# A change to a kernel

A Trainium2 kernel in raw Bass. Each change is traced through the code before it is run; then its result is given, and at the end why.

## The inputs

From the reference program:

~~~python
kernel_name = 'mk_vit_tower_cls_d2_tok_img768_r4_a4e19a'
~~~

The reference program's inputs, by name, type and shape:

~~~text
x: float32 [16, 3, 128, 128]
cls_tok: float32 [1, 1, 192]
L0_tok_ln1_g: float32 [768]
L0_tok_ln1_b: float32 [768]
L0_tok_W: float32 [768, 192]
L0_tok_b: float32 [192]
L0_tok_ln2_g: float32 [192]
L0_tok_ln2_b: float32 [192]
L0_attn_Wq: float32 [192, 192]
L0_attn_Wk: float32 [192, 192]
L0_attn_Wv: float32 [192, 192]
L0_attn_Wo: float32 [192, 192]
L0_ffn_attn_q: float32 [4, 192, 768]
L0_ffn_attn_k: float32 [4, 192, 768]
L0_ffn_attn_v: float32 [4, 192, 768]
L0_ffn_attn_o: float32 [4, 768, 192]
L0_ffn_ffn_wi: float32 [4, 192, 768]
L0_ffn_ffn_wo: float32 [4, 768, 192]
L0_ffn_ln1: float32 [4, 192]
L0_ffn_ln2: float32 [4, 192]
L0_ffn_ln_f: float32 [192]
L0_ffn_rel_emb: float32 [32, 12]
L0_ffn_gate_w: float32 [2, 192, 8]
L0_ffn_moe_w1: float32 [2, 8, 192, 768]
L0_ffn_moe_w2: float32 [2, 8, 768, 192]
L1_attn_sc_token: float32 [1, 196, 192]
L1_attn_W_qkv: float32 [192, 576]
L1_attn_W_proj: float32 [192, 192]
L1_attn_b_proj: float32 [192]
L1_ffn_w_fc_sh: float32 [192, 192]
L1_ffn_w_proj_sh: float32 [192, 192]
L1_ffn_w1: float32 [8, 192, 192]
L1_ffn_w2: float32 [8, 192, 192]
L1_ffn_router_w: float32 [8, 192]
L1_ffn_balance_bias: float32 [8]
~~~

## The kernel

This version passes the check below. Parts that the changes do not touch are left out, as marked.

~~~python
import numpy as np
import concourse.bass as bass
from concourse import mybir
from contextlib import ExitStack
F32 = mybir.dt.float32
U32 = mybir.dt.uint32
ALU = mybir.AluOpType
ACT = mybir.ActivationFunctionType
AX = mybir.AxisListType
ds = bass.ds
IMAGES, SIDE, PATCH, COLORS = 16, 8, 16, 3
D, DP = 192, 96
N = SIDE * SIDE + 1
GI = 4
G = IMAGES // GI
T = GI * N
HEADS, DH, DK = 12, 16, 64
F = 768
FC = F // 128
E = 8
SC = 196
SCH = SC // 2
HB = 6
NBUCKETS, MAX_DISTANCE = 32, 128
def bucket_one_hot():
    rel = np.arange(N - 1, -N, -1)
    nb, exact = NBUCKETS // 2, NBUCKETS // 4
    n = np.abs(rel)
    scale = np.float32(np.log(MAX_DISTANCE / exact))
    large = exact + (np.log(np.maximum(n, 1).astype(np.float32) / np.float32(exact)) / scale
                     * np.float32(nb - exact)).astype(np.int32)
    bucket = (rel > 0) * nb + np.where(n < exact, n, np.minimum(large, nb - 1))
    return (np.arange(NBUCKETS)[:, None] == bucket[None, :]).astype(np.float32)
class Count:
    LEAD = 4
    def __init__(self, sem, per):
        self.sem, self.per = sem, per
    def at(self, step, n):
        return (step + self.LEAD) * self.per + n
def vit_tower(nc, a, out):
    ctx = ExitStack()
    with ctx:
        def sb(name, shape, dt=F32):
            return ctx.enter_context(nc.sbuf_tensor(name, shape, dt))
        def ps(name, shape):
            return ctx.enter_context(nc.psum_tensor(name, shape, F32))
        counts = {}
        def count(name, engine, per=1):
            c = Count(ctx.enter_context(nc.semaphore(name)), per)
            counts.setdefault(engine, []).append(c)
            return c
        def sem(name):
            return ctx.enter_context(nc.semaphore(name))
        hT = sb("hT", [DP, 2, IMAGES * N])
        uT = sb("uT", [DP, 2, IMAGES * N])
# ... lines 56 to 73 left out
        P = sb("P", [128, GI, HEADS * N])
        PT = sb("PT", [128, 2, HEADS * N])
        hid = sb("hid", [128, 2, FC, T])
        sqg = sb("sqg", [DP, 2, T])
        sq1 = sb("sq1", [DP, 2, T])
        rn = sb("rn", [DP, T])
        biasq = sb("biasq", [N, HEADS * N])
        ident = sb("ident", [128, 128])
        ones = sb("ones", [DP, DP])
        eps5 = sb("eps5", [128, 1])
# ... lines 84 to 101 left out
        def part(p, *shape):
            n = int(np.prod(shape))
            x = moe[0:p, at[0]:at[0] + n]
            at[0] += n
            assert at[0] <= E * (2 * F + FC * D)
            names = "abcd"[:len(shape)]
            return x.rearrange(f"p ({' '.join(names)}) -> p {' '.join(names)}",
                               **dict(zip(names, shape))) if len(shape) > 1 else x
        X = part(128, COLORS * PATCH, SIDE * PATCH)
# ... lines 111 to 125 left out
        onehot = part(NBUCKETS, 2 * N - 1)
        rel = part(NBUCKETS, HEADS)
        tq = part(DP, 2, 3 * 128)
        tk = part(DP, 2, 3 * 128)
        tv = part(DP, 2, D)
        to = part(DP, 2, D)
        tmask = part(N, N)
        at[0] = 0
        lq = part(DP, 2, 3 * 128)
        lk = part(DP, 2, 3 * 128)
        lv = part(DP, 2, D)
        lp = part(DP, 2, D)
        scT = part(DP, 2, SC)
        ksc = part(128, 4, 3, SC)
        vsc = part(SCH, 2, D)
        bpr = part(DP, 2)
        PL = part(N, 2, HEADS, N + SC)
        PTo = part(128, HEADS, N)
        PTs = part(SCH, HEADS, 2, N)
        m_up = wq, wk, wv, wi
        fup = part(DP, E + 1, 2, D)
        fdn = part(DP, E + 1, 2, D)
        rtr = part(DP, 2, E)
        q3 = qT[:, 0:3, :]
        kz = hid[:, :, :, :].rearrange("p a (b j) t -> p (a b) j t", b=2)
        va = v[:, :, 0:4 * 64].rearrange("p i (a x) -> p i a x", a=4)
        yc = kT[0:N, 3:5, 0:D]
        cT = xn2
        xg = xn1
        pq = ps("pq", [128, 4, 512])
        pa = [pq[:, 0, :], pq[:, 1, :]]
        pb = [pq[:, 2, :], pq[:, 3, :]]
        py = ps("py", [128, 2, 512])
        pnc = ps("pnc", [128, 2, 512])
        pn, pc = pnc[:, 0, :], pnc[:, 1, :]
        pv_taylor = [pq[0:N, 2 * b:2 * b + 2, :].rearrange("p b x -> p (b x)") for b in range(2)]
        pv_shared = pnc[0:N, :, :].rearrange("p b x -> p (b x)")
        ctx_at = 256
        JOBS = [("q", j) for j in range(FC)] + [("k", j) for j in range(FC)]
        JOBS += [("v", i, s) for i in range(GI) for s in range(2)]
        JOBS += [("s", i, s) for i in range(GI) for s in range(2)]
        for i in range(GI):
            JOBS += [("pt", i, 0), ("pt", i, 1)]
            if i:
                JOBS += [("pv", i - 1)]
        JOBS += [("pv", GI - 1), ("o", 0), ("o", 1)]
        def place(h, starts):
            return h % starts * (HEADS // starts) + h // starts
        def by_dve(job):
            return job[0] in "so" or (job[0] == "pt" and job[2] == 1)
        NJ = len(JOBS)
        NJD = sum(by_dve(j) for j in JOBS)
        job_at = {j: k for k, j in enumerate(JOBS)}
        A2 = job_at[("pt", 0, 0)]
        assert A2 % 2 == 0 and (NJ - A2) % 4 == 2
        def bank(k):
            return pq[:, (k - A2) % 4, :] if k >= A2 else pa[k % 2]
        s_const = sem("s_const")
        s_c2 = sem("s_c2")
        s_held = sem("s_held")
        s_in = sem("s_in")
        s_tw = sem("s_tw")
        s_aw = sem("s_aw")
        s_lw = sem("s_lw")
        s_out = sem("s_out")
        l_mean = count("l_mean", "tensor")
        l_xc = count("l_xc", "vector")
        l_sq = count("l_sq", "gpsimd")
        l_var = count("l_var", "tensor")
        l_sd = count("l_sd", "scalar")
        l_inv = count("l_inv", "vector")
        l_done = count("l_done", "vector")
        t_st = sem("t_st")
        t_sd = sem("t_sd")
        t_rs = sem("t_rs")
        t_dch = sem("t_dch")
        t_xn = count("t_xn", "vector")
        t_tr = count("t_tr", "tensor", 2)
        t_ev = count("t_ev", "scalar", 6)
        t_y = count("t_y", "tensor")
        t_ych = count("t_ych", "vector", 4)
        t_ysd = count("t_ysd", "scalar")
        t_yn = count("t_yn", "vector")
        t_yt = count("t_yt", "tensor")
        t_h = count("t_h", "vector")
        t_cls = sem("t_cls")
        t_bias = sem("t_bias")
        t_bev = sem("t_bev")
        a_xg = count("a_xg", "vector")
        a_qk = count("a_qk", "tensor", 6)
        a_qkv = count("a_qkv", "scalar", 6 + GI)
        a_v = count("a_v", "tensor", GI)
# ... lines 218 to 229 left out
        w_m = sem("w_m")
        n_sq = count("n_sq", "gpsimd", 2)
        n_ms = count("n_ms", "tensor", 2)
        n_sd = count("n_sd", "scalar", 2)
# ... lines 234 to 243 left out
        p_inv = count("p_inv", "vector", GI)
        p_nrm = count("p_nrm", "gpsimd", GI)
        y_done = count("y_done", "tensor")
        y_used = count("y_used", "vector")
# ... lines 248 to 295 left out
        def credits(eng, name):
            for c in counts.get(name, []):
                eng.sem_inc(c.sem, c.LEAD * c.per)
        def wait(eng, c, step, n):
            eng.wait_ge(c.sem, c.at(step, n))
        def grp(x, g):
            return x[:, :, ds(g * T, T)]
        def over(x, n):
            return x.unsqueeze(1).broadcast_to([x.shape[0], n, x.shape[1]])
        def norms_before1(t):
            return n_ms.at(0, 0) + (t * 2 - 1 if not (isinstance(t, int) and t == 0) else 0)
        def norms_before2(t):
            return n_ms.at(0, 0) + t * 2 + 2
# ... lines 309 to 326 left out
        def _(sp):
# ... lines 328 to 352 left out
            def row(name, i):
                return a[name][ds(i, 1), :, :].rearrange("l (c p) n -> p (l c) n", c=2)
            def row128(name, i):
                return a[name][ds(i, 1), :, :].rearrange("l (j p) n -> p (l j) n", p=128)
# ... lines 357 to 391 left out
            for g in range(G):
                wait(sp, r_res, g, 1)
                for c in range(2):
                    sp.dma_start(out[c * DP:(c + 1) * DP, g * T:(g + 1) * T], hT[:, c, g * T:(g + 1) * T]).then_inc(s_out, 16)
            sp.wait_ge(s_out, 16 * 2 * G)
        TW = 16 * 14
        CONSTS = 21
        LW = 16 * (4 + 4 + 2 + 2 * E + 1)
        @block.gpsimd
        def _(pool):
            credits(pool, "gpsimd")
            for w in (tq, tk):
                pool.memset(w, 0.0).then_inc(s_const, 1)
            pool.memset(onec[:, :], 1.0).then_inc(s_const, 1)
            pool.memset(slots[:, :], 0.0).then_inc(s_const, 1)
            pool.memset(P[:, :, :], 0.0).then_inc(s_const, 1)
            pool.memset(PT[:, :, :], 0.0).then_inc(s_const, 1)
            pool.memset(ones[:, :], 1.0 / D).then_inc(s_const, 1)
            pool.memset(eps5[:, :], 1e-5).then_inc(s_const, 1)
            pool.memset(eps6[:, :], 1e-6).then_inc(s_const, 1)
            pool.memset(ident[:, :], 0.0).then_inc(s_const, 1)
            pool.memset(sel[:, :, :], 0.0).then_inc(s_const, 1)
            pool.memset(tmask, 0.5).then_inc(s_const, 1)
            pool.memset(v[:, :, :], 1.0).then_inc(s_const, 1)
            pool.iota(iot[:, :, :], [[0, GI], [1, E]], base=0, channel_multiplier=0,
                      allow_small_or_imprecise_dtypes=True).then_inc(s_const, 1)
            pool.wait_ge(s_const, 14)
            for s in range(4):
                pool.memset(slots[32 * s:32 * s + 32, s:s + 1], 1.0).then_inc(s_const, 1)
            pool.wait_ge(s_const, 18)
            pool.affine_select(out=ident[:, :], in_=ident[:, :], compare_op=ALU.not_equal, fill=1.0,
                               base=0, pattern=[[-1, 128]], channel_multiplier=1).then_inc(s_const, 1)
            pool.affine_select(out=sel[:, :, :], in_=sel[:, :, :], compare_op=ALU.not_equal, fill=1.0,
                               base=0, pattern=[[-1, E], [0, 128]], channel_multiplier=1).then_inc(s_const, 1)
            pool.affine_select(out=tmask, in_=tmask, compare_op=ALU.is_gt, fill=1.0,
                               base=0, pattern=[[-1, N]], channel_multiplier=1).then_inc(s_const, 1)
            def ln_block(k):
                with pool.Fori(0, G) as g:
                    wait(pool, l_xc, k * G + g, 1)
                    pool.tensor_tensor(sqg[:, :, :], xg[:, :, :], xg[:, :, :], ALU.mult).then_inc(l_sq.sem, 1)
            ln_block(0)
            ln_block(1)
            def n1(t):
                wait(pool, y_used, t - G, 1)
                pool.wait_ge(n_ms.sem, norms_before1(t))
                u = grp(uT, t % G)
                pool.tensor_tensor(sq1[:, :, :], u, u, ALU.mult).then_inc(n_sq.sem, 1)
            def a2(t, g):
                pass
            def a1n2(layer, t, tb, gb, kind):
                if tb is not None:
                    wait(pool, j_dve, tb, NJD)
                    pool.wait_ge(n_ms.sem, norms_before2(tb))
                    pool.tensor_tensor(sqg[:, :, :], grp(uT, gb), grp(uT, gb), ALU.mult).then_inc(n_sq.sem, 1)
                if t is not None and tb is not None:
                    n1(t + 1)
                if t is not None:
                    def norm(i):
                        wait(pool, p_inv, t, i + 1)
                        pi = P[0:N, i, :].rearrange("p (h k) -> p h k", h=HEADS)
                        pool.tensor_tensor(pi, pi, sm[:, i, :].unsqueeze(2).broadcast_to([N, HEADS, N]),
                                           ALU.mult).then_inc(p_nrm.sem, 1)
                    for i in range(GI):
                        norm(i)
            def b(kind, pair, layer, t, m, g, ta):
                pass
            wait(pool, l_done, 2 * G - 1, 1)
            t5_layers(pool, n1, a2, a1n2, b)
            with pool.Fori(0, G) as g:
                wait(pool, y_used, 4 * G - 1, 1)
                wait(pool, f_ms, g - 1, 1)
                pool.tensor_tensor(sqg[:, :, :], grp(uT, g), grp(uT, g), ALU.mult).then_inc(f_sq.sem, 1)
            wait(pool, y_done, 4 * G - 1, 1)
            for w in (lq, lk, PTo):
                pool.memset(w, 0.0).then_inc(s_c2, 1)
            ln_block(2)
            ln_block(3)
            with pool.Fori(0, G) as g:
                for e in range(E + 1):
                    hb = hid[0:DP, e % 2, 0:2, :]
                    h2 = hid[0:DP, e % 2, 2:4, :]
                    if e == 0:
                        wait(pool, r_act, g, 2)
                        wait(pool, r_dn, g - 1, E + 1)
                        pool.tensor_tensor(h2, hb, hb, ALU.mult).then_inc(r_sqr.sem, 1)
                    else:
                        wait(pool, r_mul, g, e)
                        pool.tensor_tensor(h2, hb, h2, ALU.mult).then_inc(r_sqr.sem, 1)
        @block.scalar
        def _(act):
            credits(act, "scalar")
            act.wait_ge(s_const, CONSTS)
            act.wait_ge(t_st, SIDE)
            act.activation(rs1, mv1[:, :, 1], ACT.Sqrt, bias=eps5[:, :]).then_inc(t_sd, 1)
            act.wait_ge(s_tw, TW)
            with act.Fori(0, SIDE // 2) as it:
                for par in range(2):
                    w = it * 2 + par
                    for half in range(2):
                        wait(act, t_tr, w, half + 1)
                        if half == 0:
                            wait(act, t_y, w - 2, 1)
                        for c in range(COLORS):
                            act.activation(xt[:, par, half * 3 + c, :], pa[half][:, c * 128:(c + 1) * 128],
                                           ACT.Identity, scale=gb1[:, 0, half, c:c + 1],
                                           bias=gb1[:, 1, half, c:c + 1]).then_inc(t_ev.sem, 1)
                    wait(act, t_ych, w, 3)
                    act.activation(rs2[:, par:par + 1], mv2[:, par, 1:2], ACT.Sqrt, bias=eps5[:, :]).then_inc(t_ysd.sem, 1)
            def ln_block(k):
                with act.Fori(0, G) as g:
                    wait(act, l_var, k * G + g, 1)
                    act.activation(rn[:, :], pn[0:DP, 0:T], ACT.Sqrt, bias=eps5[0:DP, :]).then_inc(l_sd.sem, 1)
            ln_block(0)
            with act.Fori(0, G) as g:
                for j in range(6):
                    wait(act, a_qk, g, j + 1)
                    if j == 0:
                        wait(act, a_s, g - 1, GI)
                    if j < 3:
                        last = act.activation(q3[:, j, :], pa[j % 2][:, 0:T], ACT.Copy)
                    else:
                        for s in range(4):
                            last = act.activation(kz[:, s, j - 3, :], pa[j % 2][:, 0:T], ACT.Copy, scale=slots[:, s:s + 1])
                    last.then_inc(a_qkv.sem, 1)
                for i in range(GI):
                    wait(act, a_v, g, i + 1)
                    act.activation(va[0:N, i, :, 0:3 * DH], pb[i % 2][0:N, 0:D].rearrange("p (a x) -> p a x", a=4),
                                   ACT.Copy).then_inc(a_qkv.sem, 1)
                for i in range(GI):
                    wait(act, a_s, g, i + 1)
                    act.activation(P[0:N, i, :].rearrange("p (b x) -> p b x", b=4), pq[0:N, :, 0:3 * N], ACT.Square,
                                   scale=0.25, bias=onec[0:N, :]).then_inc(a_sqr.sem, 1)
                for i in range(GI):
                    wait(act, a_yt, g, i + 1)
                    act.activation(cT[:, :, i * N:(i + 1) * N], pc[0:DP, 0:2 * N].rearrange("p (c n) -> p c n", c=2),
                                   ACT.Copy).then_inc(a_ct.sem, 1)
            ln_block(1)
            def n1(t):
                act.wait_ge(n_ms.sem, norms_before1(t) + 1)
                act.activation(rn[:, :], pn[0:DP, 0:T], ACT.Sqrt, bias=eps6[0:DP, :]).then_inc(n_sd.sem, 1)
            def empty(t, job, dst, src, **kw):
                wait(act, j_full, t, job_at[job] + 1)
                act.activation(dst, src, ACT.Copy).then_inc(j_act.sem, 1)
            def a2(t, g):
                for k in range(A2, NJ):
                    job = JOBS[k]
                    if by_dve(job):
                        continue
                    i = job[1]
                    if job[0] == "pt":
                        empty(t, job, PT[0:N, i % 2, 0:HB * N], bank(k)[0:N, 0:HB * N])
                    else:
                        empty(t, job, ctxT[:, :, i * N:(i + 1) * N],
                              bank(k)[:, 0:HB * N].rearrange("p (j n) -> p j n", j=FC))
            def relus(t, ks, kind, m):
                for k in ks:
                    if k == 0:
                        wait(act, y_done, t - 1, 1)
                    wait(act, u_full[kind], m, k + 1)
                    act.activation(hid[:, 0, k, :], pb[k % 2][:, 0:T], ACT.Relu).then_inc(h_act[kind].sem, 1)
            def a1n2(layer, t, tb, gb, kind):
                if t is not None:
# ... lines 554 to 556 left out
                if tb is not None:
                    act.wait_ge(n_ms.sem, norms_before2(tb) + 1)
                    act.activation(rn[:, :], pn[0:DP, 0:T], ACT.Sqrt, bias=eps6[0:DP, :]).then_inc(n_sd.sem, 1)
                if t is not None:
                    for i in range(GI):
# ... lines 562 to 564 left out
            def b(kind, pair, layer, t, m, g, ta):
# ... lines 566 to 572 left out
                if kind == 1:
                    wait(act, g_ch, m, 7)
                    act.activation(gw[:, :, 1:2], gw[:, :, 0:1], ACT.Exp).then_inc(g_exp.sem, 1)
                    for e in range(1, E + 1):
                        if e >= 2:
                            wait(act, d_done, m, e - 1)
                        for k in range(FC):
                            wait(act, u_full[1], m, e * FC + k + 1)
                            act.activation(hid[:, e % 2, k, :], pb[k % 2][:, 0:T], ACT.Gelu).then_inc(h_act[1].sem, 1)
            def exp(t, i):
                wait(act, p_sub, t, i + 1)
                act.activation(P[0:N, i, :], P[0:N, i, :], ACT.Exp).then_inc(p_exp.sem, 1)
            def a1n2_first(layer, t, tb, gb, kind):
                a1n2(layer, t, tb, gb, kind)
                if tb is None:
                    for i in range(GI):
                        exp(t, i)
            t5_layers(act, n1, a2, a1n2_first, b)
            with act.Fori(0, G) as g:
                wait(act, f_ms, g, 1)
                wait(act, f_res, g - 1, 1)
                act.activation(rn[:, :], pn[0:DP, 0:T], ACT.Sqrt, bias=eps6[0:DP, :]).then_inc(f_sd.sem, 1)
            ln_block(2)
            for j in range(3):
# ... lines 597 to 615 left out
                def exps(i, s):
                    wait(act, b_mx, g, HB * i + s + 1)
                    if s == 0:
                        wait(act, b_pt, g, HB * max(0, i - 1))
                    for h in (2 * s, 2 * s + 1):
                        last = act.activation(PL[:, i % 2, h, :], pq[0:N, h % 4, 0:N + SC], ACT.Exp, bias=mx[:, i, h:h + 1],
                                              accum_out=sm[:, i, h:h + 1])
                    last.then_inc(b_ex.sem, 1)
                def empty_ct(i):
                    wait(act, b_yt, g, i + 1)
                    act.activation(cT[:, :, i * N:(i + 1) * N], pc[0:DP, ctx_at:ctx_at + 2 * N].rearrange("p (c n) -> p c n", c=2),
                                   ACT.Copy).then_inc(b_ct.sem, 1)
# ... lines 628 to 637 left out
            with act.Fori(0, G) as g:
                wait(act, r_log, g, 1)
                act.activation(lg[:, :, :].rearrange("p i e -> p (i e)"), pn[0:N, 0:GI * E], ACT.Sigmoid).then_inc(r_sig.sem, 1)
                for e in range(E + 1):
                    wait(act, r_sqr, g, e - 1) if e >= 2 else wait(act, r_sqr, g - 1, E + 1)
                    for k in range(2):
                        wait(act, r_up, g, 2 * e + k + 1)
                        act.activation(hid[0:DP, e % 2, k, :], pb[k][0:DP, 0:T], ACT.Relu).then_inc(r_act.sem, 1)
        @block.vector
        def _(dve):
            credits(dve, "vector")
            nlink = [0]
            def link(ins, c, step, fixed=False):
                nlink[0] += 1
                ins.then_inc(c.sem, 1)
                wait(dve, c, step, nlink[0])
                if fixed:
                    dve.sem_inc(s_held, 1)
# ... lines 656 to 663 left out
            dve.wait_ge(t_sd, 1)
            dve.reciprocal(rs1, rs1).then_inc(t_rs, 1)
            dve.wait_ge(t_rs, 1)
            dve.wait_ge(s_tw, TW)
            with dve.Fori(0, SIDE // 2) as it:
                for par in range(2):
                    w = it * 2 + par
                    wait(dve, t_tr, w - 2, 2)
                    dve.tensor_scalar(xnt[:, par, :].rearrange("p (r q) -> p r q", q=PATCH),
                                      X[:, :, ds(w * PATCH, PATCH)],
                                      mv1[:, ds(w, 1), 0:1].rearrange("p a b -> p (a b)"), rs1[:, ds(w, 1)],
                                      ALU.subtract, ALU.mult).then_inc(t_xn.sem, 1)
                    nlink[0] = 0
                    wait(dve, t_y, w, 1)
# ... lines 678 to 680 left out
                    wait(dve, t_ysd, w, 1)
                    link(dve.reciprocal(rs2[:, par:par + 1], rs2[:, par:par + 1]), t_ych, w)
                    dve.tensor_scalar(ynt[:, par, :], ytk[:, par, :], mv2[:, par, 0:1], rs2[:, par:par + 1],
                                      ALU.subtract, ALU.mult).then_inc(t_yn.sem, 1)
                    wait(dve, t_yt, w, 1)
                    for c in range(2):
                        last = dve.tensor_scalar(
                            hT[:, c, :].rearrange("p (b n) -> p b n", n=N)[:, :, 1:N]
                            .rearrange("p b (h w) -> p b h w", w=SIDE)[:, :, :, ds(w, 1)]
                            .rearrange("p b h w -> p b (h w)"),
                            pn[0:DP, c * 128:(c + 1) * 128].rearrange("p (b h) -> p b h", b=IMAGES),
                            gb2[:, 0, c:c + 1], gb2[:, 1, c:c + 1], ALU.mult, ALU.add)
                    last.then_inc(t_h.sem, 1)
            for c in range(2):
                last = dve.tensor_copy(hT[:, c, 0:IMAGES * N:N], cls[:, c:c + 1].broadcast_to([DP, IMAGES]))
            last.then_inc(t_cls, 1)
            for s in range(2):
                dve.wait_ge(t_bias, s + 1)
                k0, k1 = s * 33, min(N, (s + 1) * 33)
                for b in range(2):
                    dve.tensor_copy(biasq[:, b * HB * N:(b + 1) * HB * N].rearrange("p (h k) -> p h k", h=HB)[:, :, k0:k1],
                                    pb[s][0:N, 0:(k1 - k0) * HEADS].rearrange("p (k h b) -> p b h k", b=2, h=HB)[:, b]
                                    ).then_inc(t_bev, 1)
            def ln_block(k):
                with dve.Fori(0, G) as g:
                    s = k * G + g
                    wait(dve, l_mean, s, 1)
                    wait(dve, l_done, s - 1, 1)
                    dve.tensor_tensor(xg[:, :, :], grp(hT, g), over(pn[0:DP, 0:T], 2), ALU.subtract).then_inc(l_xc.sem, 1)
                    wait(dve, l_sd, s, 1)
                    dve.reciprocal(rn[:, :], rn[:, :]).then_inc(l_inv.sem, 1)
                    wait(dve, l_inv, s, 1)
                    dve.tensor_tensor(grp(uT, g), xg[:, :, :], over(rn[:, :], 2), ALU.mult).then_inc(l_done.sem, 1)
            def own_heads(i, y, n):
                for a0 in range(0, HEADS, n):
                    last = dve.tensor_tensor(
                        yc[:, i % 2, a0 * DH:(a0 + n) * DH].rearrange("p (h d) -> p h d", h=n),
                        y[:, a0 * 64:a0 * 64 + n * (64 + DH)].rearrange("p (h x) -> p h x", x=64 + DH)[:, :, 0:DH],
                        sm[:, i, a0:a0 + n].unsqueeze(2).broadcast_to([N, n, DH]), ALU.mult)
                return last
            dve.wait_ge(t_cls, 1)
            ln_block(0)
            dve.wait_ge(s_const, CONSTS)
            with dve.Fori(0, G) as g:
                wait(dve, a_v, g - 1, GI)
                wait(dve, l_done, G - 1, 1)
                dve.tensor_copy(xg[:, :, :], grp(uT, g)).then_inc(a_xg.sem, 1)
                for i in range(GI):
                    wait(dve, a_sqr, g, i + 1)
                    p = P[0:N, i, :].rearrange("p (h n) -> p h n", h=HEADS)
                    dve.scalar_tensor_tensor(p, p, 1.0, over(tmask, HEADS), ALU.add, ALU.mult).then_inc(a_a.sem, 1)
                for i in range(GI):
                    wait(dve, a_y, g, i + 1)
                    y = pv_taylor[i % 2]
                    r = sm[:, i, :]
                    dve.reciprocal(r.unsqueeze(2), y[:, 0:HEADS * 64].rearrange("p (h x) -> p h x", x=64)[:, :, 3 * DH:3 * DH + 1]
                                   ).then_inc(a_ri.sem, 1)
                    wait(dve, a_ri, g, i + 1)
# ... lines 739 to 741 left out
                wait(dve, a_o, g, 1)
                dve.tensor_tensor(grp(hT, g), grp(hT, g), py[0:DP, :, 0:T], ALU.add).then_inc(a_res.sem, 1)
            wait(dve, a_res, G - 1, 1)
            ln_block(1)
            def norm(dst, which, g, layer, nth, signal):
                dve.wait_ge(n_sd.sem, nth)
                dve.reciprocal(rn[:, :], rn[:, :]).then_inc(n_inv.sem, 1)
                dve.wait_ge(n_inv.sem, nth)
                for c in range(2):
                    last = dve.scalar_tensor_tensor(dst[:, c, :], uT[:, c, ds(g * T, T)],
                                                    lnw[:, ds(layer, 1), which, c],
                                                    rn[:, :], ALU.mult, ALU.mult)
                last.then_inc(signal.sem, 1)
            def n1(t):
                wait(dve, j_full, t - 1, job_at[("v", GI - 1, 1)] + 1)
                norm(xn1, 0, t % G, t // G, norms_before1(t) + 1, n_x1)
            def a2(t, g):
                for i in range(GI):
                    k = job_at[("pt", i, 1)]
                    wait(dve, j_full, t, k + 1)
                    dve.tensor_copy(PT[0:N, i % 2, HB * N:], bank(k)[0:N, 0:HB * N]).then_inc(j_dve.sem, 1)
                n1(t + 1)
                for c in range(2):
                    k = job_at[("o", c)]
                    wait(dve, j_full, t, k + 1)
                    u = uT[:, c, ds(g * T, T)]
                    dve.tensor_tensor(u, u, bank(k)[0:DP, 0:T], ALU.add).then_inc(j_dve.sem, 1)
            def a1n2(layer, t, tb, gb, kind):
# ... lines 770 to 773 left out
                if t is not None:
                    def total(i):
                        wait(dve, p_exp, t, i + 1)
                        dve.reduce_sum(sm[:, i, :], P[0:N, i, :].rearrange("p (h k) -> p h k", h=HEADS), AX.X).then_inc(p_sum.sem, 1)
                        wait(dve, p_sum, t, i + 1)
                        dve.reciprocal(sm[:, i, :], sm[:, i, :]).then_inc(p_inv.sem, 1)
                    wait(dve, j_full, t - 1, NJ)
                    for i in range(GI):
# ... lines 782 to 790 left out
                        dve.tensor_tensor(pi, pi, mx[:, i, :].unsqueeze(2).broadcast_to([N, HEADS, N]),
                                          ALU.subtract).then_inc(p_sub.sem, 1)
                        if i:
                            total(i - 1)
                    total(GI - 1)
            def first_n1(t):
                if isinstance(t, int):
                    n1(t)
            def b(kind, pair, layer, t, m, g, ta):
                if kind == 1:
# ... lines 801 to 814 left out
                    wait(dve, g_cwt, m, 1)
                    dve.tensor_copy(cwT[:, :], pn[0:E, 0:T]).then_inc(g_cws.sem, 1)
                    for e in range(1, E + 1):
                        wait(dve, c_full, m, e)
                        for s in range(2):
                            wait(dve, h_act[1], m, FC * e + 3 * s + 3)
                            x = hid[:, e % 2, 3 * s:3 * s + 3, :]
                            dve.tensor_tensor(x, x, over(pc[:, 0:T], 3), ALU.mult).then_inc(h_mul.sem, 1)
                wait(dve, y_done, t, 1)
                dve.tensor_tensor(grp(uT, g), grp(uT, g), py[0:DP, :, 0:T], ALU.add).then_inc(y_used.sem, 1)
            def top2(link, src):
                for i in range(GI):
                    last = dve.max(top[:, i, :], src[:, i, :])
                link(last, fixed=True)
                for i in range(GI):
                    last = dve.max_index(idx[:, i, :], top[:, i, :], src[:, i, :])
                link(last)
                link(dve.tensor_copy(idf[:, :, :], idx[:, :, :]))
                link(dve.tensor_tensor(m1[:, :, :], iot[:, :, :], idf[:, :, 0:1].broadcast_to([N, GI, E]), ALU.is_equal))
                link(dve.tensor_tensor(m2[:, :, :], iot[:, :, :], idf[:, :, 1:2].broadcast_to([N, GI, E]), ALU.is_equal))
            dve.wait_ge(t_bev, 4)
            wait(dve, l_done, 2 * G - 1, 1)
            t5_layers(dve, first_n1, a2, a1n2, b)
            with dve.Fori(0, G) as g:
# ... lines 839 to 842 left out
                for c in range(2):
                    ins = dve.scalar_tensor_tensor(xg[:, c, :], uT[:, c, ds(g * T, T)], lnf[:, c:c + 1],
                                                   rn[:, :], ALU.mult, ALU.mult)
                    link(ins, f_ch, g)
                dve.tensor_tensor(grp(hT, g), grp(hT, g), xg[:, :, :], ALU.add).then_inc(f_res.sem, 1)
            wait(dve, f_res, G - 1, 1)
            ln_block(2)
            with dve.Fori(0, G) as g:
                wait(dve, b_v, g - 1, GI)
                wait(dve, l_done, 3 * G - 1, 1)
                dve.tensor_copy(xg[:, :, :], grp(uT, g)).then_inc(b_xg.sem, 1)
                def maxima(i, s):
                    wait(dve, b_s, g, HB * i + s + 1)
                    b = 2 * (s % 2)
                    dve.tensor_reduce(mx[:, i, 2 * s:2 * s + 2], pq[0:N, b:b + 2, 0:N + SC], AX.X, ALU.max,
                                      negate=True).then_inc(b_mx.sem, 1)
                for s in range(HB):
                    maxima(0, s)
                for i in range(GI):
# ... lines 862 to 873 left out
                    wait(dve, b_ex, g, HB * (i + 1))
                    dve.reciprocal(sm[:, i, :], sm[:, i, :]).then_inc(b_ri.sem, 1)
                    wait(dve, b_ri, g, i + 1)
                    wait(dve, b_y, g, i + 1)
# ... lines 878 to 885 left out
            with dve.Fori(0, G) as g:
                nlink[0] = 0
                wait(dve, r_dn, g - 1, E + 1)
                wait(dve, l_done, 4 * G - 1, 1)
                dve.tensor_copy(xg[:, :, :], grp(uT, g)).then_inc(r_xg.sem, 1)
                wait(dve, r_sig, g, 1)
                ch = lambda x, **kw: link(x, r_ch, g, **kw)
# ... lines 893 to 897 left out
                ch(dve.tensor_scalar(gw[:, :, 0:1], gw[:, :, 0:1], 1e-20, None, ALU.add))
                ch(dve.reciprocal(gw[:, :, 1:2], gw[:, :, 0:1]))
                assert nlink[0] == r_ch.per, nlink
                dve.tensor_tensor(cw[:, :, :], m1[:, :, :], gw[:, :, 1:2].broadcast_to([N, GI, E]), ALU.mult).then_inc(r_cw.sem, 1)
                wait(dve, r_cwt, g, 1)
                dve.tensor_copy(cwT[:, :], pn[0:E, 0:T]).then_inc(r_cws.sem, 1)
                for e in range(1, E + 1):
                    hb = hid[0:DP, e % 2, 0:2, :]
                    h2 = hid[0:DP, e % 2, 2:4, :]
                    wait(dve, r_c, g, e)
                    wait(dve, r_act, g, 2 * e + 2)
                    if e >= 2:
                        wait(dve, r_dn, g, e - 1)
                    dve.tensor_tensor(h2, hb, over(pc[0:DP, 0:T], 2), ALU.mult).then_inc(r_mul.sem, 1)
                wait(dve, r_dn, g, E + 1)
                dve.tensor_tensor(grp(hT, g), grp(hT, g), py[0:DP, :, 0:T], ALU.add).then_inc(r_res.sem, 1)
        @block.tensor
        def _(pe):
            credits(pe, "tensor")
            def mm2(dst, lhs, rhs):
                for c in range(2):
                    last = pe.matmul(dst, lhs(c), rhs(c), start=c == 0, stop=c == 1)
                return last
            pe.wait_ge(s_const, CONSTS)
            pe.wait_ge(s_tw, TW)
            with pe.Fori(0, SIDE // 2) as it:
                for par in range(2):
                    w = it * 2 + par
                    wait(pe, t_xn, w, 1)
                    for half in range(2):
                        wait(pe, t_ev, w - 1, 3 * half + 3)
                        for c in range(COLORS):
                            k = c * 256 + half * 128
                            last = pe.transpose(pa[half][:, c * 128:(c + 1) * 128], xnt[:, par, k:k + 128], ident[:, :])
                        last.then_inc(t_tr.sem, 1)
                    wait(pe, t_ev, w, 6)
                    wait(pe, t_ych, w - 1, 1)
                    for j in range(6):
                        last = pe.matmul(pb[0][:, 0:D], xt[:, par, j, :], wtok[:, j // 3, j % 3, :], start=j == 0, stop=j == 5)
                    last.then_inc(t_y.sem, 1)
                    wait(pe, t_yn, w, 1)
                    wait(pe, t_h, w - 1, 1)
                    for c in range(2):
                        last = pe.transpose(pn[0:DP, c * 128:(c + 1) * 128], ynt[:, par, c * DP:(c + 1) * DP], ident[:, :])
                    last.then_inc(t_yt.sem, 1)
            wait(pe, t_ych, SIDE - 1, 1)
            for k in range(N):
                s, kk = k // 33, k % 33
                last = pe.matmul(pb[s][0:N, kk * HEADS:(kk + 1) * HEADS], onehot[:, N - 1 - k:2 * N - 1 - k], rel,
                                 start=True, stop=True)
                if k in (32, N - 1):
                    last.then_inc(t_bias, 1)
            def ln_block(k):
                with pe.Fori(0, G) as g:
                    s = k * G + g
                    wait(pe, l_sd, s - 1, 1)
                    mm2(pn[0:DP, 0:T], lambda c: ones[:, :], lambda c: hT[:, c, ds(g * T, T)]).then_inc(l_mean.sem, 1)
                    wait(pe, l_sq, s, 1)
                    mm2(pn[0:DP, 0:T], lambda c: ones[:, :], lambda c: sqg[:, c, :]).then_inc(l_var.sem, 1)
            pe.wait_ge(t_cls, 1)
            ln_block(0)
            pe.wait_ge(s_aw, 16 * 6)
            pe.wait_ge(t_bev, 4)
            with pe.Fori(0, G) as g:
                wait(pe, a_xg, g, 1)
                for j in range(6):
                    if j < 2:
                        wait(pe, a_sqr, g - 1, GI)
                    else:
                        wait(pe, a_qkv, g, j - 1)
                    w = tq if j < 3 else tk
                    mm2(pa[j % 2][:, 0:T], lambda c: w[:, c, (j % 3) * 128:(j % 3 + 1) * 128],
                        lambda c: xg[:, c, :]).then_inc(a_qk.sem, 1)
                for i in range(GI):
                    if i < 2:
                        wait(pe, a_yn, g - 1, GI)
                    else:
                        wait(pe, a_qkv, g, 6 + i - 1)
                    mm2(pb[i % 2][0:N, 0:D], lambda c: xg[:, c, i * N:(i + 1) * N], lambda c: tv[:, c, :]).then_inc(a_v.sem, 1)
                wait(pe, a_qkv, g, 6 + GI)
                for i in range(GI):
                    wait(pe, a_sqr, g, i)
                    for h in range(HEADS):
                        last = pe.matmul(pq[0:N, h % 4, h // 4 * N:(h // 4 + 1) * N],
                                         kz[:, h % 4, h // 4, i * N:(i + 1) * N],
                                         q3[:, h // 4, i * N:(i + 1) * N], start=True, stop=True)
# ... lines 984 to 1001 left out
                for o in range(2):
                    last = mm2(py[0:DP, o, 0:T], lambda c: to[:, c, o * DP:(o + 1) * DP], lambda c: cT[:, c, :])
                last.then_inc(a_o.sem, 1)
            wait(pe, a_res, G - 1, 1)
            ln_block(1)
            def n1(t):
                pe.wait_ge(n_sq.sem, norms_before1(t) + 1)
                pe.wait_ge(n_sd.sem, norms_before1(t))
                mm2(pn[0:DP, 0:T], lambda c: ones[:, :], lambda c: sq1[:, c, :]).then_inc(n_ms.sem, 1)
            def bank_free(t, k):
                if A2 + 2 <= k < A2 + 4:
                    return
                step, kk = (t - 1, NJ + k - 2) if k < 2 else (t, k - 4 if k >= A2 + 4 else k - 2)
                mine = by_dve(JOBS[kk])
                n = sum(by_dve(j) == mine for j in JOBS[:kk + 1])
                wait(pe, j_dve if mine else j_act, step, n)
# ... lines 1018 to 1042 left out
            def a1n2(layer, t, tb, gb, kind):
                if t is not None:
                    pe.wait_ge(w_a, (layer + 1) * 4 * 16)
                    wait(pe, n_x1, t, 1)
                    for k in range(2 * FC):
                        bank_free(t, k)
                        w, j = (wq if k < FC else wk), k % FC
                        mm2(pa[k % 2][:, 0:T], lambda c: w[:, c, j * 128:(j + 1) * 128], lambda c: xn1[:, c, :]).then_inc(j_full.sem, 1)
                if tb is not None:
                    pe.wait_ge(n_sq.sem, norms_before2(tb) + 1)
                    pe.wait_ge(n_sd.sem, norms_before2(tb))
                    mm2(pn[0:DP, 0:T], lambda c: ones[:, :], lambda c: sqg[:, c, :]).then_inc(n_ms.sem, 1)
                if t is not None:
                    for i in range(GI):
                        for s in range(2):
                            k = job_at[("v", i, s)]
                            bank_free(t, k)
                            mm2(pa[k % 2][0:N, 0:F // 2], lambda c: xn1[:, c, i * N:(i + 1) * N],
                                lambda c: wv[:, c, s * F // 2:(s + 1) * F // 2]).then_inc(j_full.sem, 1)
                    if tb is None:
                        for i in range(GI):
                            scores(t, i)
            def scores(t, i):
                wait(pe, j_act, t, 2 * FC)
                for s in range(2):
                    k = job_at[("s", i, s)]
                    bank_free(t, k)
                    for hh in range(HB):
                        h = 2 * hh + s
                        r = DK * s
                        last = pe.matmul(pa[k % 2][0:N, hh * N:(hh + 1) * N],
                                         qT[r:r + DK, h // 2, i * N:(i + 1) * N],
                                         kT[r:r + DK, h // 2, i * N:(i + 1) * N], start=True, stop=True)
                    last.then_inc(j_full.sem, 1)
            def b(kind, pair, layer, t, m, g, ta):
                def up(e):
                    for k in range(FC):
# ... lines 1080 to 1087 left out
                        if e or k >= 2:
                            wait(pe, h_act[kind], m, e * FC + k - 1)
                        mm2(pb[k % 2][:, 0:T], lambda c: w[:, c, k * 128:(k + 1) * 128],
                            lambda c: xn2[:, c, :]).then_inc(u_full[kind].sem, 1)
                def down(e, experts):
                    w = wf[:, :, :] if e == 0 else w2[:, e - 1]
                    for o in range(2):
                        for k in range(FC):
                            last = pe.matmul(py[0:DP, o, 0:T], w[:, k, o * DP:(o + 1) * DP], hid[:, e % 2, k, :],
                                             start=e == 0 and k == 0, stop=e == experts and k == FC - 1)
                    return last
# ... lines 1099 to 1103 left out
                if kind == 1:
                    pe.wait_ge(w_m, (pair + 1) * (2 * E + 1) * 16)
                    for i in range(GI):
                        last = mm2(pn[0:N, i * E:(i + 1) * E], lambda c: xn2[:, c, i * N:(i + 1) * N], lambda c: gate[:, c, :])
                    last.then_inc(g_log.sem, 1)
                    up(1)
# ... lines 1110 to 1114 left out
                    return
                last.then_inc(d_done.sem, 1)
                wait(pe, g_cw, m, 1)
                for i in range(GI):
                    last = pe.transpose(pn[0:E, i * N:(i + 1) * N], cw[:, i, :], ident[0:N, 0:N])
                last.then_inc(g_cwt.sem, 1)
                wait(pe, g_cws, m, 1)
                for e in range(1, E + 1):
                    pe.matmul(pc[:, 0:T], sel[:, e - 1, :], cwT[:, :], start=True, stop=True).then_inc(c_full.sem, 1)
                    if e < E:
                        up(e + 1)
                    wait(pe, h_mul, m, 2 * e)
                    last = down(e, E)
                    last.then_inc((d_done if e < E else y_done).sem, 1)
            wait(pe, l_sd, 2 * G - 1, 1)
            t5_layers(pe, n1, a2, a1n2, b)
            with pe.Fori(0, G) as g:
                wait(pe, f_sq, g, 1)
                wait(pe, f_sd, g - 1, 1)
                mm2(pn[0:DP, 0:T], lambda c: ones[:, :], lambda c: sqg[:, c, :]).then_inc(f_ms.sem, 1)
            wait(pe, f_res, G - 1, 1)
            wait(pe, f_sd, G - 1, 1)
            ln_block(2)
            pe.wait_ge(s_lw, LW)
            for j in range(3):
                if j == 2:
                    pe.wait_ge(b_scv, 1)
                mm2(pa[j % 2][:, 0:SC], lambda c: lk[:, c, j * 128:(j + 1) * 128], lambda c: scT[:, c, :]).then_inc(b_sc, 1)
            for j in range(2):
                mm2(pb[j][0:SCH, 0:D], lambda c: scT[:, c, j * SCH:(j + 1) * SCH], lambda c: lv[:, c, :]).then_inc(b_sc, 1)
            pe.wait_ge(b_scv, 5)
            with pe.Fori(0, G) as g:
                wait(pe, b_xg, g, 1)
                for j in range(6):
                    if j < 2:
                        wait(pe, b_ex, g - 1, HB * GI)
                    else:
                        wait(pe, b_qkv, g, j - 1)
                    w = lq if j < 3 else lk
                    mm2(pa[j % 2][:, 0:T], lambda c: w[:, c, (j % 3) * 128:(j % 3 + 1) * 128],
                        lambda c: xg[:, c, :]).then_inc(b_qk.sem, 1)
                for i in range(GI):
                    if i >= 2:
                        wait(pe, b_qkv, g, 6 + i - 1)
                    mm2(pb[i % 2][0:N, 0:D], lambda c: xg[:, c, i * N:(i + 1) * N], lambda c: lv[:, c, :]).then_inc(b_v.sem, 1)
                wait(pe, b_qkv, g, 6 + GI)
                def two_scores(i, s):
                    if HB * i + s >= 2:
                        wait(pe, b_ex, g, HB * i + s - 1)
                    for h in (2 * s, 2 * s + 1):
                        q = q3[:, h // 4, i * N:(i + 1) * N]
                        pe.matmul(pq[0:N, h % 4, 0:N], q, kz[:, h % 4, h // 4, i * N:(i + 1) * N], start=True, stop=True)
                        last = pe.matmul(pq[0:N, h % 4, N:N + SC], q, ksc[:, h % 4, h // 4, :], start=True, stop=True)
                    last.then_inc(b_s.sem, 1)
                def transpose_ctx(i):
                    wait(pe, b_yn, g, i + 1)
                    wait(pe, b_ct, g, i)
                    for c in range(2):
                        last = pe.transpose(pc[0:DP, ctx_at + c * N:ctx_at + (c + 1) * N], yc[:, i % 2, c * DP:(c + 1) * DP], ident[0:N, 0:N])
                    last.then_inc(b_yt.sem, 1)
# ... lines 1175 to 1212 left out
            ln_block(3)
            wait(pe, l_sd, 4 * G - 1, 1)
            with pe.Fori(0, G) as g:
                wait(pe, r_xg, g, 1)
# ... lines 1217 to 1220 left out
                def up(e):
                    for k in range(2):
                        if e:
                            wait(pe, r_act, g, 2 * e + k - 1)
                        mm2(pb[k][0:DP, 0:T], lambda c: fup[:, e, c, k * DP:(k + 1) * DP],
                            lambda c: xg[:, c, :]).then_inc(r_up.sem, 1)
                def down(e):
                    for o in range(2):
                        for c in range(2):
                            last = pe.matmul(py[0:DP, o, 0:T], fdn[:, e, c, o * DP:(o + 1) * DP], hid[0:DP, e % 2, 2 + c, :],
                                             start=e == 0 and c == 0, stop=e == E and c == 1)
                    last.then_inc(r_dn.sem, 1)
# ... lines 1233 to 1250 left out
_AS_THEY_ARE = [
# ... lines 1252 to 1256 left out
def kernel(**inputs):
# ... lines 1258 to 1276 left out
    a = {n[3:]: nc.dram_tensor(n, x.shape, _mybir.dt.from_np(x.dtype), kind="ExternalInput").ap()
         for n, x in arrays.items()}
    out = nc.dram_tensor("out_T", (D, IMAGES * N), F32, kind="ExternalOutput").ap()
# ... lines 1280 to 1283 left out
~~~

## The check

Each version is built for the chip and then run in the instruction-level simulator with its race detector on. The run must end, and the outputs must be finite and agree with the reference within bounds. A version can fail by a data race, a semaphore race, a deadlock, NaN or inf, wrong values, a read of memory that it has not written, or a refusal by the build. The simulator fills memory that was never written with NaN and refuses most reads of bytes that still belong to an earlier tile.

## Change 1, to the kernel above

~~~diff
--- before.py
+++ after.py
@@ -147,6 +147,8 @@
         fdn = part(DP, E + 1, 2, D)
         rtr = part(DP, 2, E)
         q3 = qT[:, 0:3, :]
+        lsq = hid[0:DP, :, :, :].rearrange("p a j t -> p (a j) t")[:, 0:2 * G, :].rearrange("p (g c) t -> p g c t", c=2)
+        lrn = hid[0:DP, 1, 2:2 + G, :]
         kz = hid[:, :, :, :].rearrange("p a (b j) t -> p (a b) j t", b=2)
         va = v[:, :, 0:4 * 64].rearrange("p i (a x) -> p i a x", a=4)
         yc = kT[0:N, 3:5, 0:D]
@@ -190,7 +192,8 @@
         s_out = sem("s_out")
         l_mean = count("l_mean", "tensor")
         l_xc = count("l_xc", "vector")
-        l_sq = count("l_sq", "gpsimd")
+        l_sq0 = count("l_sq0", "gpsimd")
+        l_sq1 = count("l_sq1", "scalar")
         l_var = count("l_var", "tensor")
         l_sd = count("l_sd", "scalar")
         l_inv = count("l_inv", "vector")
@@ -426,9 +429,9 @@
             pool.affine_select(out=tmask, in_=tmask, compare_op=ALU.is_gt, fill=1.0,
                                base=0, pattern=[[-1, N]], channel_multiplier=1).then_inc(s_const, 1)
             def ln_block(k):
-                with pool.Fori(0, G) as g:
+                for g in range(G):
                     wait(pool, l_xc, k * G + g, 1)
-                    pool.tensor_tensor(sqg[:, :, :], xg[:, :, :], xg[:, :, :], ALU.mult).then_inc(l_sq.sem, 1)
+                    pool.tensor_tensor(lsq[:, g, 0, :], grp(uT, g)[:, 0, :], grp(uT, g)[:, 0, :], ALU.mult).then_inc(l_sq0.sem, 1)
             ln_block(0)
             ln_block(1)
             def n1(t):
@@ -498,9 +501,12 @@
                     wait(act, t_ych, w, 3)
                     act.activation(rs2[:, par:par + 1], mv2[:, par, 1:2], ACT.Sqrt, bias=eps5[:, :]).then_inc(t_ysd.sem, 1)
             def ln_block(k):
-                with act.Fori(0, G) as g:
+                for g in range(G):
+                    wait(act, l_xc, k * G + g, 1)
+                    act.activation(lsq[:, g, 1, :], grp(uT, g)[:, 1, :], ACT.Square).then_inc(l_sq1.sem, 1)
+                for g in range(G):
                     wait(act, l_var, k * G + g, 1)
-                    act.activation(rn[:, :], pn[0:DP, 0:T], ACT.Sqrt, bias=eps5[0:DP, :]).then_inc(l_sd.sem, 1)
+                    act.activation(lrn[:, g, :], pq[0:DP, g, 0:T], ACT.Sqrt, bias=eps5[0:DP, :]).then_inc(l_sd.sem, 1)
             ln_block(0)
             with act.Fori(0, G) as g:
                 for j in range(6):
@@ -702,15 +708,15 @@
                                     pb[s][0:N, 0:(k1 - k0) * HEADS].rearrange("p (k h b) -> p b h k", b=2, h=HB)[:, b]
                                     ).then_inc(t_bev, 1)
             def ln_block(k):
-                with dve.Fori(0, G) as g:
+                for g in range(G):
+                    wait(dve, l_mean, k * G + g, 1)
+                    dve.tensor_tensor(grp(uT, g), grp(hT, g), over(pq[0:DP, g, 0:T], 2), ALU.subtract).then_inc(l_xc.sem, 1)
+                for g in range(G):
                     s = k * G + g
-                    wait(dve, l_mean, s, 1)
-                    wait(dve, l_done, s - 1, 1)
-                    dve.tensor_tensor(xg[:, :, :], grp(hT, g), over(pn[0:DP, 0:T], 2), ALU.subtract).then_inc(l_xc.sem, 1)
                     wait(dve, l_sd, s, 1)
-                    dve.reciprocal(rn[:, :], rn[:, :]).then_inc(l_inv.sem, 1)
+                    dve.reciprocal(lrn[:, g, :], lrn[:, g, :]).then_inc(l_inv.sem, 1)
                     wait(dve, l_inv, s, 1)
-                    dve.tensor_tensor(grp(uT, g), xg[:, :, :], over(rn[:, :], 2), ALU.mult).then_inc(l_done.sem, 1)
+                    dve.tensor_tensor(grp(uT, g), grp(uT, g), over(lrn[:, g, :], 2), ALU.mult).then_inc(l_done.sem, 1)
             def own_heads(i, y, n):
                 for a0 in range(0, HEADS, n):
                     last = dve.tensor_tensor(
@@ -948,13 +954,14 @@
                 if k in (32, N - 1):
                     last.then_inc(t_bias, 1)
             def ln_block(k):
-                with pe.Fori(0, G) as g:
-                    s = k * G + g
-                    wait(pe, l_sd, s - 1, 1)
-                    mm2(pn[0:DP, 0:T], lambda c: ones[:, :], lambda c: hT[:, c, ds(g * T, T)]).then_inc(l_mean.sem, 1)
-                    wait(pe, l_sq, s, 1)
-                    mm2(pn[0:DP, 0:T], lambda c: ones[:, :], lambda c: sqg[:, c, :]).then_inc(l_var.sem, 1)
+                for g in range(G):
+                    mm2(pq[0:DP, g, 0:T], lambda c: ones[:, :], lambda c: grp(hT, g)[:, c, :]).then_inc(l_mean.sem, 1)
+                for g in range(G):
+                    wait(pe, l_sq0, k * G + g, 1)
+                    wait(pe, l_sq1, k * G + g, 1)
+                    mm2(pq[0:DP, g, 0:T], lambda c: ones[:, :], lambda c: lsq[:, g, c, :]).then_inc(l_var.sem, 1)
             pe.wait_ge(t_cls, 1)
+            pe.wait_ge(t_bev, 4)
             ln_block(0)
             pe.wait_ge(s_aw, 16 * 6)
             pe.wait_ge(t_bev, 4)
~~~

### Trace

1. The hunks in order.
 - Views: `lsq` is `hid` rows 0..95, flattened slots 0..7 as (g, c). `lrn` is `hid[0:DP, 1, 2:6, :]`, flattened slots 8..11.
 - Semaphores: `l_sq` becomes `l_sq0` (gpsimd) and `l_sq1` (scalar), each with `per` 1.
 - Pool: squares half 0 of `grp(uT, g)` into `lsq[:, g, 0, :]`.
 - Scalar: four Squares of half 1 into `lsq[:, g, 1, :]`, then four Sqrts from `pq[0:DP, g, 0:T]` into `lrn[:, g, :]`.
 - Vector: four subtractions into `uT`, then four reciprocal and multiply pairs in place.
 - Tensor: four mean matmul pairs into `pq` banks 0..3 without waits, then four variance pairs into the same banks. The wait `wait(pe, l_sd, s - 1, 1)` is removed, and `pe.wait_ge(t_bev, 4)` is added before block 0.

2. Shapes and views. T = 4 * 65 = 260 and FC = 6, so `hid` has 12 slots of 260 floats. `lsq` takes 8 slots and `lrn` takes 4, so they are disjoint. A bank holds 512 floats, and 260 fit. Half 1 of `uT` still starts at row 0, as do `lsq` and `lrn`. Pool touches only SBUF. Every new operand is legal for its engine.

3. Semaphore values. `credits` gives each count 4. For k = 0, g = 0 the wait on `l_sq0` is (0 + 4) + 0 + 1 = 5, met by Pool's first increment. For k = 1, g = 2 it is 4 + 6 + 1 = 11, after seven increments. For k = 3, g = 3 it is 20, after sixteen. `l_sq1` follows the same numbers, each count has one incrementing engine, and `l_mean`, `l_xc`, `l_var` and `l_sd` match too.

4. Does the variance matmul overwrite a mean still being read? For g = 0, PE waits `l_sq0` >= 5 and `l_sq1` >= 5. Both squares come after `l_xc`, which the subtraction reading bank 0 posts. The same holds for g = 3. While DVE reads bank g, PE is writing another bank. This closes on the `l_xc` to `l_sq` chain.

5. Does the in-place multiply on `uT` overtake the squares? DVE waits `l_sd` for s, which follows `l_var`, which follows both squares of that group. `lrn` is written by the Sqrt before `l_sd`, and the multiply waits `l_inv` after the reciprocal. No gap.

6. Deadlock? PE means need nothing from the others; DVE subtractions need the means; squares need `l_xc`; variances need squares; Sqrts need variances; multiplies need Sqrts. Act finishes all four Squares before any Sqrt, and those need only `l_xc`. There is no cycle.

7. Block 0 entry: banks 0 and 1 were read by Act for `t_ev`, and PE has waited `wait(pe, t_ev, w, 6)` for the last w. Banks 2 and 3 held the bias results, and the added `t_bev` >= 4 covers DVE's reads. Exit: PE next writes `pa[0]` after `wait(pe, a_xg, g, 1)`. DVE posts that after `wait(dve, l_done, G - 1, 1)`, hence after all four Sqrts. The later Act writes to `kz` pass through `a_qk`, so DVE's `lrn` reads are over as well.

8. Block 1 entry: `wait(pe, a_res, G - 1, 1)` comes after the DVE and Act reads of `pq`, because the projections feeding `a_o` need them. PE's reads of `kz` precede `l_mean`; the Trainium skill states that matmuls complete in program order. Exit: `wait(pe, l_sd, 2 * G - 1, 1)` stands before `t5_layers`, so the `pa` writes there follow the Sqrts. Parts of `a1n2` and `t5_layers` are left out, but their first `pq` write lies behind that wait.

9. Block 2 entry: `wait(pe, f_res, G - 1, 1)` and `wait(pe, f_sd, G - 1, 1)` put DVE's and Act's earlier reads before the new means.

10. Block 2 exit. The lines on PE are `ln_block(2)`, `pe.wait_ge(s_lw, LW)`, then `mm2(pa[j % 2][:, 0:SC], ... lk ...)` for j = 0, 1, 2. `pa[0]` is `pq[:, 0, :]` and `pa[1]` is `pq[:, 1, :]`, the banks holding the variances of groups 0 and 1. Does anything make PE wait for Act's Sqrts of them?

11. Walk for k = 2. PE's last wait in the block is `l_sq1` at 4 + 11 + 1 = 16. Act posts that with its fourth Square, before its first Sqrt. PE then runs the variance for g = 3 and reaches `s_lw`, a count of weight loads. If those have landed, the j = 0 matmul writes bank 0 at once. Act may only be starting `act.activation(lrn[:, 0, :], pq[0:DP, 0, 0:T], ACT.Sqrt, ...)`, whose only wait is `l_var` for s = 8. No increment after that Sqrt is waited on by PE before j = 0 or j = 1.

12. Does `b_scv` help? `pe.wait_ge(b_scv, 1)` applies only at j = 2, which also puts the later `pb` writes behind it. The j = 0 and j = 1 writes come first. The SP lines that issue the `s_lw` loads are left out; the loads fill `lq`, `lk` and other weights, and no printed line ties them to `l_sd`. In the earlier code the variance sat in `pn`, so `pa` did not need such a tie.

13. The clash is an Act read and a PE write of the same rows 0..95, columns 0..195, of one bank. The Trainium skill's PSUM page says two engines on one bank and quadrant at once raise a collision, and that semaphores must guard by bank.

14. Block 3 exit: `wait(pe, l_sd, 4 * G - 1, 1)` precedes the router loop, so the `pb` writes there are covered. Block 3's entry depends on lines left out.

15. Weighing: the recurrences, counts and `hid` reuse hold on the printed lines. The exposed place is the exit of block 2, where PE overwrites `pa[0]` and `pa[1]` without order against Act's Sqrts. Wrong values could follow on some schedules, but the unordered access is there on each. The forecast is a data race reported on PSUM banks 0 and 1.

Verdict before the run: it fails with a data race (chance of passing: 6 in 100).

### Result

The version failed with a data race.

~~~text
PsumBankConflict: PSUM bank conflict (core 0): PE WRITE(pq) and the earlier Activation READ(pq) both use PSUM bank 0, partitions 0-31, and nothing orders them: the earlier instruction is Activation instruction #1223 and engine PE is only synchronized with Activation instructions through #1222.
Prior Instruction I-2092 : ACT Activation wait:S[l_var]>=13 out=[dt.float32@hid_set+2080:[[3120, 96], [1, 260]]] in=[dt.float32@pq_set:[[2048, 96], [1, 260]], dt.float32@eps5_set:[[1, 96], [1, 1]], 1, 0] func=ActivationFunctionType.Sqrt  update:S[l_sd]++1
Current Instruction I-7497 :  PE Matmult wait:S[s_lw]>=432 out=[dt.float32@pq_set:[[2048, 128], [1, 196]]] in=[dt.float32@moe_set+2304:[[21504, 96], [1, 196]], dt.float32@moe_set+768:[[21504, 96], [1, 128]]] start_tensor_calc=True stop_tensor_calc=False tile_size=(128, 128) tile_position=(0, 0) 
~~~

## Trying a fix

Steps 10 to 13 found this. PE's write after `s_lw` >= 432 is the j = 0 `lk` matmul, 196 columns; the Activation read at `l_var` >= 13 is the group 0 Sqrt of block 2. PE must wait for `l_sd` before reusing those banks.

~~~diff
--- before.py
+++ after.py
@@ -1143,4 +1143,5 @@
             wait(pe, f_sd, G - 1, 1)
             ln_block(2)
+            wait(pe, l_sd, 3 * G - 1, 1)
             pe.wait_ge(s_lw, LW)
             for j in range(3):
~~~

The new wait asks for 11 + 4 + 1 = 16, which is the credit of four plus twelve Sqrts, so all four reads of block 2 precede the `lk` matmuls. Those Sqrts need only variances that PE has already issued, so no cycle arises. Blocks 0, 1 and 3 have such a tie at their exits. The remaining risk is the entry of block 3, on left-out lines, where a wait on the residual is likely. Chance of passing: 88 in 100.

The patched version passed the check.

The run confirms that the added wait orders the `lk` matmuls after the Sqrts of block 2; the patched version was not run on a chip. The patch cures the fault and keeps the whole change. The wait is wider than the j = 0 matmul needs: that matmul reuses only the bank of group 0, yet waits for all four Sqrts. The forecast's remark on block 3's entry was a guess at left-out lines, where the check reported nothing.

## Why change 1 failed

The rule is that accesses to one PSUM bank and quadrant by two engines must be ordered; the Trainium skill's PSUM page states it. Before the change the block used only `pn`, so its Sqrts never read the banks of `pa`. A chip would be exposed too: overlap raises `PSUM_COLLISION` and can corrupt the read, and a write that lands before the Sqrt replaces its input. The failing version on a chip was not run.

The trace in hindsight. The forecast was right. Steps 10 and 11 decided it, and they hold. The message names bank 0; bank 1 follows from the same code but is not named. Step 12 leaned partly on the SP loads that are left out; the message confirms that waiting for `s_lw` gave no order. Step 14 left block 3's entry open because of lines left out. The patched version has the same entry, and the checker reported nothing there.

To carry over. When a block's intermediate results move to other PSUM banks, check at each call of the block that its accesses to those banks are ordered against other engines' accesses before and after it, by a direct wait or through a chain of waits. A wait on weight loads or on an earlier stage of the same reader's queue does not by itself supply that order.
